# A change to a kernel

A Trainium2 kernel in raw Bass. Each change is traced through the code before it is run; then its result is given, and at the end why.

## The inputs

From the reference program:

~~~python
kernel_name = 'mk_adj_preln_d4_adj_r2_106a88'
~~~

The reference program's inputs, by name, type and shape:

~~~text
x: float32 [3327, 128]
adj: float32 [3327, 3327]
L0_gnn_W: float32 [128, 128]
L0_gnn_b: float32 [128]
L1_gnn_W: float32 [128, 128]
L1_gnn_a_l: float32 [4, 32]
L1_gnn_a_r: float32 [4, 32]
L2_gnn_gat_W: float32 [3, 128, 128]
L2_gnn_gat_a: float32 [3, 256, 1]
L2_gnn_edge_Wih: float32 [384, 128]
L2_gnn_edge_Whh: float32 [384, 128]
L2_gnn_edge_bih: float32 [384]
L2_gnn_edge_bhh: float32 [384]
L2_gnn_node_Wih: float32 [384, 128]
L2_gnn_node_Whh: float32 [384, 128]
L2_gnn_node_bih: float32 [384]
L2_gnn_node_bhh: float32 [384]
L3_gnn_W1: float32 [64, 128]
L3_gnn_W2: float32 [64, 64]
L3_gnn_W3: float32 [64, 128]
L3_gnn_U1: float32 [2, 128, 128]
L3_gnn_U2: float32 [2, 128, 128]
L3_gnn_ln_g: float32 [128]
L3_gnn_ln_b: float32 [128]
~~~

## The kernel

This version passes the check below. Parts that the changes do not touch are left out, as marked.

~~~python
import concourse.bass as bass
from concourse import mybir
from contextlib import ExitStack
F32 = mybir.dt.float32
BF16 = mybir.dt.bfloat16
ALU = mybir.AluOpType
ACT = mybir.ActivationFunctionType
X = mybir.AxisListType.X
ADD, SUB, MUL, MAX, MIN = ALU.add, ALU.subtract, ALU.mult, ALU.max, ALU.min
ds = bass.ds
P = 128
NODES = 3327
T = (NODES + P - 1) // P
NP = T * P
BANK = 512
NB = (NP + BANK - 1) // BANK
PER = BANK // P
BANKS = [(b, b * BANK, min(BANK, NP - b * BANK)) for b in range(NB)]
# ... lines 19 to 24 left out
WMAX = max(n for _, n in CHUNKS)
D_ATTN, STEPS, TOP_P = 64, 2, 0.9
# ... lines 27 to 31 left out
        self.engine, self.sem, self.base, self.k, self.i, self.per = engine, sem, 0, 0, None, 0
# ... lines 33 to 37 left out
        at = self.base + self.k
# ... lines 39 to 52 left out
        self.nc, self.ctx, self.d, self.out = nc, ctx, d, out
        self.names = {}
        self.counted = []
        sb = self.sb
        self.ps = ctx.enter_context(nc.psum_tensor("psum", [P, 8, BANK], F32))
        self.psf = self.ps[:, :, :].rearrange("p b c -> p (b c)")
        self.x = sb("x", [P, T, P])
        self.h = sb("h", [P, T, P])
        self.hT = sb("hT", [P, NP])
        self.ident = sb("ident", [P, P])
# ... lines 63 to 69 left out
    def sb(self, name, shape, dt=F32, ctx=None):
        return (ctx or self.ctx).enter_context(self.nc.sbuf_tensor(name, shape, dt))
    def sem(self, name, ctx):
        n = self.names[name] = self.names.get(name, 0) + 1
        handle = ctx.enter_context(self.nc.semaphore(f"{name}_{n}"))
        self.counted.append(handle)
        return handle
# ... lines 77 to 79 left out
        def _(pool):
            for handle in k.counted:
                pool.sem_clear(handle)
# ... lines 83 to 85 left out
def layer_norm(k, who, source=None, affine=None):
    nc, ctx = k.nc, ExitStack()
    source = k.x if source is None else source
    with ctx:
# ... lines 90 to 93 left out
        turned, taken_dve, taken_act = (k.sem(n, ctx) for n in ("ln_turned", "ln_taken_dve", "ln_taken_act"))
        own, own_act = k.sem("ln_dve", ctx), k.sem("ln_act", ctx)
        block = ctx.enter_context(nc.Block())
# ... lines 97 to 138 left out
        def _(pe):
            if affine:
                return
            pe.wait_ge(h_ready, 1)
            for b, c, w in BANKS:
                for t in range(c // P, (c + w) // P):
                    last = nc.tensor.transpose(k.psf[:, t * P:(t + 1) * P], k.h[:, t, :], k.ident[:, :])
                last.then_inc(turned, 1)
def propagate(k, source, who, ring=3, self_loops=False):
    nc, ctx = k.nc, ExitStack()
    first = 2
    assert (T - first) % ring == 0
    rounds = (T - first) // ring
    with ctx:
# ... lines 153 to 156 left out
        block = ctx.enter_context(nc.Block())
# ... lines 158 to 178 left out
        def _(pool):
            def pick(j, slot, before):
                if not isinstance(j, int) or j >= ring:
                    pool.wait_ge(used, j - (ring - 1))
                nc.gpsimd.tensor_copy(v[:, slot, :], source[:, ds(j, 1), :].rearrange("p o c -> p (o c)")).then_inc(picked, 1)
# ... lines 184 to 204 left out
def load_constants(k, c):
    nc, ctx = k.nc, ExitStack()
    ring = 4
    with ctx:
# ... lines 209 to 216 left out
        zeroed, ident_ready, blocks_zero, summed, own = (
            k.sem(n, ctx) for n in ("ident_zeroed", "ident_ready", "blocks_zero", "summed", "deg_dve"))
        block = ctx.enter_context(nc.Block())
        d = k.d
        first, rest = T % ring, T // ring
        @block.scalar
        def _(act):
            pairs = [(k.x[:, :, :], d["x"]), (k.diag[:, :], d["diag"])]
# ... lines 225 to 245 left out
        def _(pool):
            nc.gpsimd.memset(c["a_blocks"][:], 0.0).then_inc(blocks_zero, 1)
            nc.gpsimd.memset(k.ident[:], 0.0).then_inc(zeroed, 1)
            pool.wait_ge(zeroed, 1)
            nc.gpsimd.affine_select(out=k.ident[:], in_=k.ident[:], compare_op=ALU.not_equal, fill=1.0,
                                    base=0, pattern=[[-1, P]], channel_multiplier=1).then_inc(ident_ready, 1)
            pool.wait_ge(ident_ready, 1)
            pool.wait_ge(most_ready, 1)
            nc.gpsimd.partition_all_reduce(most_all[:, :], most[:, :], P, bass.bass_isa.ReduceOp.max
                                           ).then_inc(most_spread, 1)
# ... lines 256 to 291 left out
        block = ctx.enter_context(nc.Block())
        @block.sync
        def _(sp):
            for n in shapes:
                source = d[n].to_broadcast([P, rows[n]]) if n in rows else d[n]
                sp.dma_start(c[n][:], source).then_inc(arrived, 16)
            sp.wait_ge(arrived, 16 * len(shapes))
def layer0(k, c):
    nc, ctx = k.nc, ExitStack()
    with ctx:
        y = k.sb("l0_source", [P, T, P], ctx=ctx)
        dinv = k.sb("dinv", [P, T], ctx=ctx)
        with ExitStack() as inner:
            dp, root, own = (k.sem(n, inner) for n in ("l0_deg", "l0_root", "l0_own"))
# ... lines 306 to 319 left out
            def _(act):
                act.wait_ge(dp, 1)
                nc.scalar.activation(k.s2[:, :], k.s1[:, :], ACT.Sqrt).then_inc(root, 1)
        propagate(k, y, "l0")
        agg = k.sb("l0_agg", [P, NP], ctx=ctx)
        z = k.sb("l0_z", [P, T, P], ctx=ctx)
        with ExitStack() as inner:
            taken_dve, taken_act, made, own = (k.sem(n, inner) for n in ("l0_td", "l0_ta", "l0_made", "l0_dve"))
            block = inner.enter_context(nc.Block())
            @block.scalar
            def _(act):
                for b, col, w in BANKS[1::2]:
                    nc.scalar.copy(agg[:, col:col + w], k.psf[:, col:col + w]).then_inc(taken_act, 1)
            @block.tensor
            def _(pe):
                pe.wait_ge(taken_dve, len(BANKS[0::2]))
                pe.wait_ge(taken_act, len(BANKS[1::2]))
                for b, col, w in BANKS:
                    for t in range(col // P, (col + w) // P):
                        last = nc.tensor.matmul(k.psf[:, t * P:(t + 1) * P], agg[:, t * P:(t + 1) * P],
                                                c["w0T"][:, :], start=True, stop=True)
                    last.then_inc(made, 1)
# ... lines 342 to 364 left out
def layer1(k, c):
    nc, ctx = k.nc, ExitStack()
# ... lines 367 to 369 left out
    with ctx:
# ... lines 371 to 375 left out
        with ExitStack() as inner:
# ... lines 377 to 387 left out
            u_made, u_taken, wh_made, rmax_ready, rall_ready, shifted, tabled, wh_act, own = (
# ... lines 389 to 419 left out
            def _(pool):
                pool.wait_ge(rmax_ready, 1)
                nc.gpsimd.partition_all_reduce(rall[:, :], rmax[:, :], P, bass.bass_isa.ReduceOp.max).then_inc(rall_ready, 1)
                pool.wait_ge(rall_ready, 1)
# ... lines 424 to 457 left out
        with ExitStack() as inner:
            made, taken = k.sem("l1_lb_made", inner), k.sem("l1_lb_taken", inner)
            taken_dve = k.sem("l1_lb_taken_dve", inner)
            block = inner.enter_context(nc.Block())
            @block.tensor
            def _(pe):
                for h in range(H):
                    for b, col, w in BANKS:
                        if h:
                            pe.wait_ge(*((taken_dve, (h - 1) * 4 + b // 2 + 1) if b % 2 == 0 else
                                         (taken, (h - 1) * 3 + b // 2 + 1)))
                        nc.tensor.matmul(k.psf[:, col:col + w], ub[:, h, :], k.hT[:, col:col + w], start=True,
                                         stop=True).then_inc(made, 1)
            @block.scalar
            def _(act):
                for h in range(H):
                    for b, col, w in BANKS[1::2]:
                        act.wait_ge(made, h * NB + b + 1)
                        nc.scalar.copy(lb[:, h, col:col + w], k.psf[:, col:col + w]).then_inc(taken, 1)
            @block.vector
            def _(dve):
                for h in range(H):
                    for b, col, w in BANKS[0::2]:
                        dve.wait_ge(made, h * NB + b + 1)
                        nc.vector.tensor_copy(lb[:, h, col:col + w], k.psf[:, col:col + w]).then_inc(taken_dve, 1)
# ... lines 483 to 494 left out
        freed, signs_ready, g_ready, g_free, taken, sums_used, mins, exps, own, init = (
            k.sem("l1_" + n, ctx) for n in ("freed", "signs_ready", "g_ready", "g_free", "taken", "sums_used", "mins", "exps",
                                            "dve", "zeros"))
        block = ctx.enter_context(nc.Block())
# ... lines 499 to 512 left out
        def _(dve):
# ... lines 514 to 516 left out
            for ic, (i0, n) in enumerate(CHUNKS):
                w = n * P
                with dve.Fori(0, T // ring) as r:
                    link.enter(r, ring)
                    for u in range(ring):
                        j = r * ring + u
                        dve.wait_ge(loaded[u], (r + (ic * (T // ring) + 1)) * 16)
                        own_block = a[:, u, ds(diagonal_block(dve, j, i0, n, WMAX), P)]
# ... lines 525 to 604 left out
def to_features(k, source, dest, who):
    nc = k.nc
    with ExitStack() as ctx:
        turned, taken_dve, taken_act = (k.sem(f"tf_{n}", ctx) for n in ("turned", "taken_dve", "taken_act"))
        block = ctx.enter_context(nc.Block())
        @block.tensor
        def _(pe):
            for b, c, w in BANKS:
                for t in range(c // P, (c + w) // P):
                    last = nc.tensor.transpose(k.psf[:, t * P:(t + 1) * P], source[:, t, :], k.ident[:, :])
                last.then_inc(turned, 1)
        @block.vector
        def _(dve):
            for b, c, w in BANKS[0::2]:
                dve.wait_ge(turned, b + 1)
                nc.vector.tensor_copy(dest[:, c:c + w], k.psf[:, c:c + w]).then_inc(taken_dve, 1)
        @block.scalar
        def _(act):
            for b, c, w in BANKS[1::2]:
                act.wait_ge(turned, b + 1)
                nc.scalar.copy(dest[:, c:c + w], k.psf[:, c:c + w]).then_inc(taken_act, 1)
def spread_rows(k, columns, dest, who):
    nc = k.nc
    heads = dest.shape[1]
    with ExitStack() as ctx:
        made, taken_dve, taken_act = (k.sem(f"sr_{n}", ctx) for n in ("made", "taken_dve", "taken_act"))
        block = ctx.enter_context(nc.Block())
# ... lines 632 to 644 left out
        def _(dve):
            for h in range(heads):
                for b, c, w in BANKS[0::2]:
                    dve.wait_ge(made, h * NB + b + 1)
                    nc.vector.tensor_copy(dest[:, h, c:c + w], k.psf[:, c:c + w]).then_inc(taken_dve, 1)
        @block.scalar
        def _(act):
            for h in range(heads):
                for b, c, w in BANKS[1::2]:
                    act.wait_ge(made, h * NB + b + 1)
                    nc.scalar.copy(dest[:, h, c:c + w], k.psf[:, c:c + w]).then_inc(taken_act, 1)
def where_signed(k, engine, signed=True):
    flag = engine.value_load(k.signed[0:1, 0:1], min_val=0, max_val=1)
    return engine.If(flag > 0) if signed else engine.If(flag < 1)
def signed_sums(k, hs, not_ident, nsT, spT, smT):
    nc, ctx = k.nc, ExitStack()
    ring = 4
    with ctx:
# ... lines 663 to 668 left out
        ready, free, picked, taken_act, taken_dve, init, cleared = (
            k.sem("ss_" + n, ctx) for n in ("ready", "free", "picked", "taken_act", "taken_dve", "zeros", "cleared"))
        block = ctx.enter_context(nc.Block())
# ... lines 672 to 678 left out
        def _(sp):
            for ic, (i0, n) in enumerate(CHUNKS):
                def load(j, u, turn):
                    sp.wait_ge(free, j + (ic * T + 1))
                    sp.dma_start(a[:, u, 0:n * P], k.d["adjT"][ds(j * P, P), i0 * P:(i0 + n) * P]
                                 ).then_inc(loaded[u], 16)
                tiles_of(sp, ic, load)
        @block.gpsimd
        def _(pool):
            for ic in range(len(CHUNKS)):
                def pick(j, u, turn):
                    pool.wait_ge(free, j + (ic * T + 1))
                    nc.gpsimd.tensor_copy(hv[:, u, :], k.h[:, ds(j, 1), :].rearrange("p o c -> p (o c)")
                                          ).then_inc(picked, 1)
                tiles_of(pool, ic, pick)
# ... lines 694 to 719 left out
        def _(act):
            for ic, (i0, n) in enumerate(CHUNKS):
                act.wait_ge(free, (ic + 1) * T + ring)
                (_, col, hw) = halves(i0, n)[1]
                nc.scalar.copy(spT[:, col:col + hw], k.ps[:, 3, 0:hw])
                for b, (c0, col, hw) in zip((4, 5), halves(i0, n)):
                    last = nc.scalar.copy(smT[:, col:col + hw], k.ps[:, b, 0:hw])
                last.then_inc(taken_act, 1)
# ... lines 728 to 756 left out
def attention_logits(k, c, spT, smT, et, tau, top, yt):
    nc, ctx = k.nc, ExitStack()
    H = L2_HEADS
    with ctx:
# ... lines 761 to 766 left out
        made, taken, logits, ends_ready, spread, scaled, exped, own = (
            k.sem("al_" + n, ctx) for n in ("made", "taken", "logits", "ends", "spread", "scaled", "exped", "dve"))
        block = ctx.enter_context(nc.Block())
# ... lines 770 to 806 left out
        def _(pool):
            pool.wait_ge(ends_ready, 1)
            nc.gpsimd.partition_all_reduce(ends_all[:, :], ends[:, :], P, bass.bass_isa.ReduceOp.max
                                           ).then_inc(spread, 1)
        @block.scalar
        def _(act):
            act.wait_ge(scaled, 1)
            nc.scalar.activation(yt[:, :, :], yf[:, :, :], ACT.Exp).then_inc(exped, 1)
def row_guards(k, not_ident, yt, tau, top, guards):
    nc, ctx = k.nc, ExitStack()
    H, ring = L2_HEADS, 2
    R = T // ring
    with ctx:
# ... lines 820 to 826 left out
        ready, free, freed, clipped, logged, init, own = (
            k.sem("rg_" + n, ctx) for n in ("ready", "free", "freed", "clipped", "logged", "zeros", "dve"))
        block = ctx.enter_context(nc.Block())
        @block.sync
        def _(sp):
            for u in range(ring):
                sp.dma_start(a[:, u, :], k.d["adjT"][u * P:(u + 1) * P, :]).then_inc(loaded[u], 16)
            with sp.Fori(1, R) as r:
                for u in range(ring):
                    j = r * ring + u
                    sp.wait_ge(ready, j - (ring - 1))
                    sp.dma_start(a[:, u, :], k.d["adjT"][ds(j * P, P), :]).then_inc(loaded[u], 16)
        @block.vector
        def _(dve):
            link = Chain(dve, own)
            nc.vector.memset(zeros[:, :], 0.0).then_inc(init, 1)
            with dve.Fori(0, R) as r:
                link.enter(r, ring)
                for u in range(ring):
                    j = r * ring + u
                    dve.wait_ge(loaded[u], (r + 1) * 16)
                    own_block = a[:, u, ds(j * P, P)]
# ... lines 849 to 859 left out
        def _(act):
            act.wait_ge(clipped, 1)
            nc.scalar.activation(sums[:, :], sums[:, :], ACT.Ln).then_inc(logged, 1)
# ... lines 863 to 880 left out
def signed_attention(k, c, not_ident, neg_et, gb, es):
    nc, ctx = k.nc, ExitStack()
# ... lines 883 to 885 left out
    with ctx:
# ... lines 887 to 902 left out
        taken_act, taken_dve, projected, summed, init = (
            k.sem("sa_" + n, ctx) for n in ("taken_act", "taken_dve", "projected", "summed", "zeros"))
        block = ctx.enter_context(nc.Block())
# ... lines 906 to 923 left out
        def _(pool):
            for ic in range(len(CHUNKS)):
                def pick(s, m):
                    with pool.Fori(0, R) as r:
                        for u in range(ring):
                            j = r * ring + u
                            pool.wait_ge(m.free, j * H + (ic * T + 1) * H)
                            nc.gpsimd.tensor_copy(hv[:, u, :], k.h[:, ds(j, 1), :].rearrange("p o c -> p (o c)")
                                                  ).then_inc(m.picked, 1)
                chunk_passes(pool, ic, pick)
# ... lines 934 to 959 left out
        def _(dve):
# ... lines 961 to 966 left out
            for ic, (i0, n) in enumerate(CHUNKS):
                w = n * P
                def weigh(s, m):
                    compare, keep = signs[s]
                    link = chains[s]
                    with dve.Fori(0, R) as r:
                        link.enter(r, 2 * ring)
                        for u in range(ring):
                            j = r * ring + u
                            dve.wait_ge(m.loaded[u], (r + (ic * R + 1)) * 16)
                            own_block = a[:, u, ds(diagonal_block(dve, j, i0, n, WMAX), P)]
# ... lines 978 to 980 left out
                            for h in range(H):
                                dve.wait_ge(m.exped, j * H + (ic * T * H + h + 1))
                                product = nc.vector.tensor_tensor(wa[:, u, h, 0:w], q[:, u, h, 0:w], a[:, u, 0:w], MUL)
# ... lines 984 to 991 left out
                nc.vector.reciprocal(rden[:, :], rden[:, :]).then_inc(taken_dve, 1)
                dve.wait_ge(taken_dve, ic + 1)
                dve.wait_ge(projected, ic + 1)
                for h in range(H):
                    for i in range(n):
                        out, term = es[:, i0 + i, :], k.ps[:, i, h * P:(h + 1) * P]
                        scale = rden[:, h * WMAX + i:h * WMAX + i + 1]
# ... lines 999 to 1006 left out
        def _(pe):
            pe.wait_ge(init, 1)
            acc = dict(start=False, stop=False, skip_group_check=True)
            for ic, (i0, n) in enumerate(CHUNKS):
# ... lines 1011 to 1034 left out
                pe.wait_ge(taken_act, ic + 1)
                pe.wait_ge(taken_dve, ic + 1)
# ... lines 1037 to 1041 left out
def gru(k, inT, wih, whh, bih, bhh, who):
    nc, ctx = k.nc, ExitStack()
    groups = [(t, min(PER, T - t)) for t in range(0, T, PER)]
    RZ, IN, HN = slice(0, 2 * P), slice(2 * P, 3 * P), slice(3 * P, 4 * P)
    with ctx:
# ... lines 1047 to 1049 left out
        made, added, sig, mixed, tanh, own = (
            k.sem("gru_" + n, ctx) for n in ("made", "added", "sig", "mixed", "tanh", "dve"))
        block = ctx.enter_context(nc.Block())
        @block.tensor
        def _(pe):
            for g, (t0, n) in enumerate(groups):
# ... lines 1056 to 1063 left out
                last.then_inc(made, 1)
        @block.scalar
        def _(act):
            for g, (t0, n) in enumerate(groups):
                act.wait_ge(added, g + 1)
                nc.scalar.activation(gate[:, 0:n, RZ], gate[:, 0:n, RZ], ACT.Sigmoid).then_inc(sig, 1)
                act.wait_ge(mixed, g + 1)
                nc.scalar.activation(n_t[:, 0:n, :], n_t[:, 0:n, :], ACT.Tanh).then_inc(tanh, 1)
        @block.vector
        def _(dve):
# ... lines 1074 to 1077 left out
            for g, (t0, n) in enumerate(groups):
                dve.wait_ge(made, g + 1)
                b0 = (g % 2) * PER
                nc.vector.tensor_tensor(gate[:, 0:n, :], k.ps[:, b0:b0 + n, :],
                                        bias[:, :].unsqueeze(1).to_broadcast([P, n, 4 * P]), ADD).then_inc(added, 1)
# ... lines 1083 to 1085 left out
                nc.vector.tensor_tensor(n_t[:, 0:n, :], n_t[:, 0:n, :], gate[:, 0:n, IN], ADD).then_inc(mixed, 1)
# ... lines 1087 to 1092 left out
def layer2(k, c):
    nc = k.nc
    H = L2_HEADS
    with ExitStack() as ctx:
# ... lines 1097 to 1103 left out
        with ExitStack() as inner:
            spT = k.sb("l2_spT", [P, NP], ctx=inner)
            smT = k.sb("l2_smT", [P, NP], ctx=inner)
            hs = k.sb("l2_hs", [P, T, 3, P], BF16, ctx=inner)
            with ExitStack() as first:
                rest = k.sb("l2_rest", [P, T, P], ctx=first)
                own = k.sem("l2_dve", first)
                block = first.enter_context(nc.Block())
                @block.vector
                def _(dve):
                    link = Chain(dve, own)
                    link(nc.vector.tensor_scalar(not_ident[:, :], k.ident[:, :], -1.0, 1.0, MUL, ADD))
                    link(nc.vector.tensor_copy(rest[:, :, :], k.h[:, :, :]))
                    split_bf16(link, nc, [hs[:, :, n, :] for n in range(3)], rest[:, :, :])
# ... lines 1118 to 1121 left out
        with ExitStack() as inner:
            gb = k.sb("l2_gb", [P, H, NP], ctx=inner)
            spread_rows(k, lambda t, h: guards[:, t * H + h:t * H + h + 1], gb, "l2")
            signed_attention(k, c, not_ident, et, gb, es)
# ... lines 1126 to 1173 stand in the diff
        made, taken_dve, taken_act = (k.sem("qk_" + n, ctx) for n in ("made", "taken_dve", "taken_act"))
        block = ctx.enter_context(nc.Block())
        jobs = [(c["l3w1T"], xaT, q1T), (c["l3w3T"], xaT, kT), (c["l3w2T"], q1T, qT)]
        EVEN, ODD = len(BANKS[0::2]), len(BANKS[1::2])
        @block.tensor
        def _(pe):
            for n, (w, source, _) in enumerate(jobs):
                if n == 2:
                    pe.wait_ge(taken_dve, EVEN)
                    pe.wait_ge(taken_act, ODD)
                for b, col, wd in BANKS:
                    if n and b % 2 == 0:
                        pe.wait_ge(taken_dve, (n - 1) * EVEN + b // 2 + 1)
                    elif n:
                        pe.wait_ge(taken_act, (n - 1) * ODD + b // 2 + 1)
                    nc.tensor.matmul(k.psf[0:D_ATTN, col:col + wd], w[:], source[:, col:col + wd], start=True,
                                     stop=True).then_inc(made, 1)
        @block.vector
        def _(dve):
            for n, (_, _, dest) in enumerate(jobs):
                for b, col, wd in BANKS[0::2]:
                    dve.wait_ge(made, n * NB + b + 1)
                    nc.vector.tensor_copy(dest[:, col:col + wd], k.psf[0:D_ATTN, col:col + wd]).then_inc(taken_dve, 1)
        @block.scalar
        def _(act):
            for n, (_, _, dest) in enumerate(jobs):
# ... lines 1200 to 1220 stand in the diff
        reach, step, least, high, below, need, cut, flag = (
            small(n, 1) for n in ("reach", "step", "least", "high", "below", "need", "cut", "flag"))
        best, sums, sums2 = (small(n, 12) for n in ("best", "sums", "sums2"))
        hits = small("hits", 8)
        flag_row, open_rows = small("flag_row", P), small("open_rows", 1, mybir.dt.int32)
        neg_thr, neg_goal = small("neg_thr", SLOTS), small("neg_goal", SLOTS)
# ... lines 1227 to 1234 stand in the diff
        assert PAIRS == 3 + 2 * LOOPED
        def pairs(engine, body, chain=None, links=0):
            body(0, 0, 0)
            with engine.Fori(0, LOOPED) as n:
# ... lines 1239 to 1246 left out
        def has(i):
            return not isinstance(i, int) or 0 <= i < T
        def late(i, first):
            return not isinstance(i, int) or i >= first
        @block.sync
        def _(sp):
# ... lines 1253 to 1266 stand in the diff
                link = Chain(pool, own_pool)
                pool.wait_ge(exped, i + 1)
                link(nc.gpsimd.tensor_tensor(neg_goal[:, at], total[:, at], neg_share[:, :], MUL))
                nc.gpsimd.memset(neg_thr[:, at], -exp(-half_range[0])).then_inc(decided, 1)
                for n in range(SHARED):
                    before = r * (2 * SHARED) - 2 * SHARED + 2 * n
                    pool.wait_ge(passed, before + 1)
                    link(nc.gpsimd.tensor_tensor(count[:, :], signs[:, :], halves[:, :], MUL))
                    link(nc.gpsimd.tensor_scalar(product[:, :], count[:, :], NODES / 2, neg_thr[:, at], ADD, MUL))
                    pool.wait_ge(passed, before + 2)
                    link(nc.gpsimd.tensor_tensor(neg_reach[:, :], product[:, :], excess[:, :], SUB))
                    up, down = exp(half_range[n + 1]), exp(-half_range[n + 1])
                    link(nc.gpsimd.tensor_scalar(pstep[:, :], neg_reach[:, :], neg_goal[:, at], up - down, ALU.is_le,
                                                 MUL))
                    nc.gpsimd.tensor_scalar(neg_thr[:, at], pstep[:, :], down, neg_thr[:, at], ADD, MUL
                                            ).then_inc(decided, 1)
# ... lines 1283 to 1294 stand in the diff
        @block.tensor
        def _(pe):
# ... lines 1297 to 1305 stand in the diff
                for g, t0, n in groups:
                    if late(i, 1) or g >= 2:
                        pe.wait_ge(taken, i * NB + (g - 1))
                    for t in range(n):
                        last = nc.tensor.transpose(k.ps[:, TB + (slot * NB + g) % 2, t * P:(t + 1) * P],
                                                   p[:, slot, (t0 + t) * P:(t0 + t + 1) * P], k.ident[:, :])
                    last.then_inc(turned, 1)
                if late(i, 2):
                    pe.wait_ge(out_read, i - 1)
                for g, t0, n in groups:
                    pe.wait_ge(taken, i * NB + (g + 1))
                    for j in range(t0, t0 + n):
# ... lines 1318 to 1333 stand in the diff
        def _(act):
            def copy_logits(i, slot, banks=BANKS):
                for b, col, w in banks:
                    act.wait_ge(logits, i * NB + (b + 1))
# ... lines 1338 to 1344 stand in the diff
                    if g == 0 and late(i, 1):
                        act.wait_ge(multiplied, i)
                    nc.scalar.copy(pT[:, t0:t0 + n, :].rearrange("p t c -> p (t c)"),
                                   k.ps[:, TB + (slot * NB + g) % 2, 0:n * P]).then_inc(taken, 1)
            def exponentials(i, slot):
# ... lines 1350 to 1373 stand in the diff
                slot = (s + 2) % SLOTS
                at = slice(slot, slot + 1)
                for n in range(SHARED):
                    if has(a + 2):
                        act.wait_ge(exped, a + 3)
                        if late(r, 1) or n > 0:
                            act.wait_ge(passed, r * (2 * SHARED) + 2 * n)
                        act.wait_ge(decided, r * (SHARED + 1) + (n + 1))
                        nc.scalar.activation(junk[:, :], p[:, slot, 0:NODES], ACT.Sign, bias=neg_thr[:, at],
                                             accum_out=signs[:, 0:1]).then_inc(passed, 1)
                    take_over(2 * n)
                    if has(a + 2):
                        act.wait_ge(passed, r * (2 * SHARED) + (2 * n + 1))
                        nc.scalar.activation(junk[:, :], p[:, slot, 0:NODES], ACT.Relu, bias=neg_thr[:, at],
                                             accum_out=excess[:, 0:1]).then_inc(passed, 1)
                    take_over(2 * n + 1)
            pairs(act, pair)
            copy_turned(T - 1, (T - 1) % SLOTS)
        @block.vector
        def _(dve):
            link = Chain(dve, own)
            nc.vector.memset(p[:, :, NODES:NP], 0.0).then_inc(padded, 1)
            for buffer in (best, sums, sums2):
                link(nc.vector.memset(buffer[:, 0:4], 0.0))
            def largest(i, slot):
                dve.wait_ge(copied, i * NB + NB)
                link(nc.vector.reduce_max(top[:, slot:slot + 1], p[:, slot, 0:NODES], X))
                nc.vector.tensor_scalar(top[:, slot:slot + 1], top[:, slot:slot + 1], -1.0, None, MUL
                                        ).then_inc(topped, 1)
# ... lines 1403 to 1413 left out
            def pick_cut(i, slot):
# ... lines 1415 to 1428 left out
                nc.vector.tensor_scalar(flag[:, :], need[:, :], 0.0, None, ALU.is_le).then_inc(flagged, 1)
            def go_further(i, slot):
                at = slice(slot, slot + 1)
                dve.wait_ge(flag_moved, i * 16 + 16)
# ... lines 1433 to 1435 left out
                with dve.If(some > 0):
                    dve.sem_clear(further)
                    chain = Chain(dve, further)
                    search(chain, slot, range(SEARCH_ROUNDS, ALL_ROUNDS))
                    chain(nc.vector.tensor_scalar(cut[:, :], thr[:, at], exp(-half_range[ALL_ROUNDS]), None, MUL))
            def mask(i, slot):
                at = slice(slot, slot + 1)
                nc.vector.scalar_tensor_tensor(p[:, slot, 0:NODES], p[:, slot, 0:NODES], cut[:, 0:1],
                                               p[:, slot, 0:NODES], ALU.is_ge, MUL, accum_out=rden[:, at]
                                               ).then_inc(masked, 1)
                dve.wait_ge(masked, i + 1)
                link(nc.vector.tensor_tensor(rden[:, at], rden[:, at], least[:, :], MAX))
                link(nc.vector.reciprocal(rden[:, at], rden[:, at]))
            def read_out(i, slot):
# ... lines 1450 to 1459 stand in the diff
                    link(nc.vector.tensor_scalar(thr[:, s:s + 1], neg_thr[:, s:s + 1], -1.0, None, MUL))
                    search(link, s, range(SHARED, SEARCH_ROUNDS))
                else:
                    dve.wait_ge(exped, 1)
# ... lines 1464 to 1467 left out
                dve.wait_ge(exped, b + 1)
                begin(sb)
                link(nc.vector.memset(thr[:, sb:sb + 1], exp(-half_range[0])))
                search(link, sb, range(FILL))
                go_further(a, s)
                mask(a, s)
# ... lines 1474 to 1479 stand in the diff
                pick_cut(b, sb)
                read_out(a, s)
                if has(a + 4):
                    largest(a + 4, s)
                go_further(b, sb)
                mask(b, sb)
            A_LINKS = 2 + 3 * (SEARCH_ROUNDS - SHARED)
# ... lines 1487 to 1492 stand in the diff
    with ExitStack() as ctx:
        made = k.sem("ap_made", ctx)
        block = ctx.enter_context(nc.Block())
        @block.tensor
        def _(pe):
            for b, col, wd in BANKS:
                for t in range(col // P, (col + wd) // P):
                    last = nc.tensor.matmul(k.psf[:, t * P:(t + 1) * P], sourceT[:, t * P:(t + 1) * P], w, start=True,
                                            stop=True)
                last.then_inc(made, 1)
        @block.vector
        def _(dve):
            for b, col, wd in BANKS:
                dve.wait_ge(made, b + 1)
                zs = z[:, col // P:(col + wd) // P, :]
                nc.vector.tensor_tensor(zs, zs, k.psf[:, col:col + wd].rearrange("p (t c) -> p t c", c=P), ADD)
def layer3(k, c):
    nc = k.nc
    with ExitStack() as ctx:
# ... lines 1512 to 1546 stand in the diff
    with ctx:
        k = Kernel(nc, ctx, d, out)
        c = {n: k.sb(n + "_sb", list(s)) for n, s in dict(
# ... lines 1550 to 1567 left out
def store(k):
    nc = k.nc
    with ExitStack() as ctx:
        stored = k.sem("stored", ctx)
        block = ctx.enter_context(nc.Block())
        @block.sync
        def _(sp):
            sp.dma_start(k.out, k.x[:, :, :]).then_inc(stored, 16)
            sp.wait_ge(stored, 16)
def kernel(**inputs):
# ... lines 1578 to 1580 left out
    def packed(a):
        return np.ascontiguousarray(a.reshape(T, P, -1).transpose(1, 0, 2))
    g = {n: np.asarray(a) for n, a in inputs.items()}
    pad = NP - NODES
    adj = np.pad(g["adj"], ((0, pad), (0, pad)))
    row = lambda n: np.ascontiguousarray(g[n].reshape(1, -1))
    turn = lambda n: np.ascontiguousarray(g[n].T)
# ... lines 1588 to 1593 stand in the diff
        gat_w=side(g["L2_gnn_gat_W"]), gat_wT=side(g["L2_gnn_gat_W"].transpose(0, 2, 1)),
        gat_a=np.ascontiguousarray(g["L2_gnn_gat_a"].reshape(L2_HEADS, 2, P).transpose(2, 0, 1).reshape(P, -1)),
        ewihT=turn("L2_gnn_edge_Wih"), ewhhT=turn("L2_gnn_edge_Whh"), nwihT=turn("L2_gnn_node_Wih"),
# ... lines 1597 to 1599 left out
        u1T=side(g["L3_gnn_U1"].transpose(0, 2, 1)), u2T=side(g["L3_gnn_U2"].transpose(0, 2, 1)))
# ... lines 1601 to 1607 left out
    return np.ascontiguousarray(r.results[0]["out_x"].transpose(1, 0, 2).reshape(NP, P)[:NODES])
~~~

## The check

Each version is built for the chip and then run in the instruction-level simulator with its race detector on. The run must end, and the outputs must be finite and agree with the reference within bounds. A version can fail by a data race, a semaphore race, a deadlock, NaN or inf, wrong values, a read of memory that it has not written, or a refusal by the build. The simulator fills memory that was never written with NaN and refuses most reads of bytes that still belong to an earlier tile. The race detector takes semaphore waits and drains, with what follows from them, as order. Queue order serves between TensorE's matmuls and transposes, except in the row-tile case below; on another engine it does not order a compute instruction's write after an earlier compute instruction's read, whatever the distance. It also counts as data races, when nothing orders them, two engines on one PSUM bank and 32-partition quadrant, reads included; two matmuls from different row tiles of one tiling mode into one bank and quadrant; and two Pool instructions in which different Q7 cores both read or both write the same 16 partitions, the cores being counted from each operand's start partition. A wait on an engine's compute instruction covers its earlier compute instructions. Most reads of SBUF or PSUM bytes last written under another tensor's name are refused, padding included.

## Change 1, to the kernel above

~~~diff
--- before.py
+++ after.py
@@ -1126,48 +1126,6 @@
         gru(k, nsT, c["ewihT"], c["ewhhT"], c["ebih"], c["ebhh"], "edge")
         to_features(k, es, nsT, "l2")
         gru(k, nsT, c["nwihT"], c["nwhhT"], c["nbih"], c["nbhh"], "node")
-def random_walk(k, xf, rdeg, u1T, z, first):
-    nc = k.nc
-    with ExitStack() as ctx:
-        agg = k.sb(f"rw_agg_{first}", [P, NP], ctx=ctx)
-        taken_dve, taken_act, made, read = (
-            k.sem("rw_" + n, ctx) for n in ("taken_dve", "taken_act", "made", "read"))
-        block = ctx.enter_context(nc.Block())
-        pairs = [(t, min(2, T - t)) for t in range(0, T, 2)]
-        @block.scalar
-        def _(act):
-            for b, col, w in BANKS[1::2]:
-                nc.scalar.copy(agg[:, col:col + w], k.psf[:, col:col + w]).then_inc(taken_act, 1)
-        @block.tensor
-        def _(pe):
-            pe.wait_ge(taken_dve, len(BANKS[0::2]))
-            pe.wait_ge(taken_act, len(BANKS[1::2]))
-            for g, (t0, n) in enumerate(pairs):
-                if g >= 8:
-                    pe.wait_ge(read, g - 7)
-                for i in range(n):
-                    at = slice((t0 + i) * P, (t0 + i + 1) * P)
-                    for m, mat in enumerate((u1T, k.ident[:, :])):
-                        last = nc.tensor.matmul(k.ps[:, g % 8, (2 * i + m) * P:(2 * i + m + 1) * P], agg[:, at], mat,
-                                                start=True, stop=True)
-                last.then_inc(made, 1)
-        @block.vector
-        def _(dve):
-            for b, col, w in BANKS[0::2]:
-                nc.vector.tensor_copy(agg[:, col:col + w], k.psf[:, col:col + w]).then_inc(taken_dve, 1)
-            for g, (t0, n) in enumerate(pairs):
-                dve.wait_ge(made, g + 1)
-                for i in range(n):
-                    t = t0 + i
-                    scale = rdeg[:, t:t + 1]
-                    product = k.ps[:, g % 8, 2 * i * P:(2 * i + 1) * P]
-                    if first:
-                        nc.vector.tensor_scalar(z[:, t, :], product, scale, None, MUL)
-                    else:
-                        nc.vector.scalar_tensor_tensor(z[:, t, :], product, scale, z[:, t, :], MUL, ADD)
-                    last = nc.vector.tensor_scalar(xf[:, t, :], k.ps[:, g % 8, (2 * i + 1) * P:(2 * i + 2) * P], scale,
-                                                   None, MUL)
-                last.then_inc(read, 1)
 def queries_and_keys(k, c, xaT, q1T, qT, kT, who):
     nc = k.nc
     with ExitStack() as ctx:
@@ -1200,21 +1158,24 @@
                 for b, col, wd in BANKS[1::2]:
                     act.wait_ge(made, n * NB + b + 1)
                     nc.scalar.copy(dest[:, col:col + wd], k.psf[0:D_ATTN, col:col + wd]).then_inc(taken_act, 1)
-def top_p_attention(k, qT, kT, xa, out, who):
+def attend_and_walk(k, qT, kT, xa, out, xf, xf_out, rdeg, u1T, z, who):
     nc, ctx = k.nc, ExitStack()
     from math import exp
     half_range = [SEARCH_SPAN / 2 ** (n + 1) for n in range(ALL_ROUNDS + 1)]
     groups = [(g, g * PER, min(PER, T - g * PER)) for g in range(NB)]
-    LB, TB, OB = 0, 4, 6
+    LB, WB, TB, OB = 0, 3, 4, 6
+    AGG, BY_U1, TURNED_BACK = (slice(n * P, (n + 1) * P) for n in range(3))
     SLOTS, PAIRS = 4, T // 2
     SHARED, FILL = 12, 1
     MIDWAY = SEARCH_ROUNDS // 2
-    TURNED_B, LOGITS_B, TURNED_A, LOGITS_A = 0, 6, 10, 16
+    TURNED_B, WALKED_A, LOGITS_B, TURNED_A, WALKED_B, LOGITS_A = 0, 5, 6, 10, 15, 16
     with ctx:
         p = k.sb(f"ta_p_{who}", [P, SLOTS, NP], ctx=ctx)
         chosen = k.sb(f"ta_chosen_{who}", [P, NODES], ctx=ctx)
         junk = k.sb(f"ta_junk_{who}", [P, NODES], BF16, ctx=ctx)
         pT = k.sb(f"ta_pT_{who}", [P, T, P], ctx=ctx)
+        sumsT = k.sb(f"ta_sumsT_{who}", [P, P], ctx=ctx)
+        rows_of_adj = k.hT
         qs = k.sb(f"ta_q_{who}", [D_ATTN, 2, P], ctx=ctx)
         small = lambda name, n, dt=F32: k.sb(f"ta_{name}_{who}", [P, n], dt, ctx=ctx)
         top, total, goal, thr, rden = (small(n, SLOTS) for n in ("top", "total", "goal", "thr", "rden"))
@@ -1227,8 +1188,9 @@
         signs, excess, count, product, neg_reach, pstep, neg_share, halves = (small(n, 1) for n in (
             "signs", "excess", "count", "product", "neg_reach", "pstep", "neg_share", "halves"))
         names = ("padded", "q_ready", "logits", "copied", "topped", "exped", "masked", "turned", "taken", "multiplied",
-                 "out_read", "own", "own_pool", "passed", "decided", "flagged", "flag_moved", "further")
-        (padded, q_ready, logits, copied, topped, exped, masked, turned, taken, multiplied, out_read, own, own_pool,
+                 "out_read", "adj_loaded", "looped", "walked", "sums_taken", "walk_made", "walk_read", "own", "own_pool", "passed", "decided", "flagged", "flag_moved", "further")
+        (padded, q_ready, logits, copied, topped, exped, masked, turned, taken, multiplied, out_read, adj_loaded, looped, walked,
+         sums_taken, walk_made, walk_read, own, own_pool,
          passed, decided, flagged, flag_moved, further) = (k.sem("ta_" + n, ctx) for n in names)
         block = ctx.enter_context(nc.Block())
         LOOPED = (PAIRS - 3) // 2
@@ -1253,14 +1215,16 @@
             def move_flags(i):
                 sp.wait_ge(flagged, i + 1)
                 sp.dma_start(flag_row[0:1, :], flag[:, 0:1]).then_inc(flag_moved, 16)
-            with sp.Fori(0, T) as i:
+            def load_adj(i):
+                sp.dma_start(rows_of_adj[:, :], k.d["adj_tiles"][ds(i * P, P), :]).then_inc(adj_loaded, 16)
+            load_adj(0)
+            with sp.Fori(0, T - 1) as i:
                 move_flags(i)
+                sp.wait_ge(walked, i + 1)
+                load_adj(i + 1)
+            move_flags(T - 1)
         @block.gpsimd
         def _(pool):
-            def pick(i, slot):
-                if late(i, 2):
-                    pool.wait_ge(logits, i * NB - NB)
-                nc.gpsimd.tensor_copy(qs[:, slot % 2, :], qT[:, ds(i * P, P)]).then_inc(q_ready, 1)
             def decide(r, i, s):
                 at = slice(s, s + 1)
                 pool.sem_clear(own_pool)
@@ -1283,12 +1247,7 @@
             link = Chain(pool, own_pool)
             link(nc.gpsimd.memset(neg_share[:, :], -TOP_P))
             link(nc.gpsimd.memset(halves[:, :], 0.5))
-            for i in range(3):
-                pick(i, i)
             def pair(r, a, s):
-                for o in (3, 4):
-                    if has(a + o):
-                        pick(a + o, s + o)
                 if has(a + 2):
                     decide(r + 1, a + 2, (s + 2) % SLOTS)
             pairs(pool, pair)
@@ -1297,9 +1256,11 @@
             def make_logits(i, slot):
                 pe.wait_ge(q_ready, i + 1)
                 for b, col, w in BANKS:
-                    if late(i, 1) or b >= 4:
-                        pe.wait_ge(copied, i * NB + (b - 3))
-                    nc.tensor.matmul(k.ps[:, LB + (slot * NB + b) % 4, 0:w], qs[:, slot % 2, :], kT[:, col:col + w],
+                    if b >= 3:
+                        pe.wait_ge(copied, i * NB + (b - 2))
+                    elif b == 0 and late(i, 1):
+                        pe.wait_ge(copied, i * NB)
+                    nc.tensor.matmul(k.ps[:, LB + b % 3, 0:w], qs[:, slot % 2, :], kT[:, col:col + w],
                                      start=True, stop=True).then_inc(logits, 1)
             def turn_and_multiply(i, slot):
                 pe.wait_ge(masked, i + 1)
@@ -1318,16 +1279,34 @@
                         last = nc.tensor.matmul(k.ps[:, OB + slot % 2, 0:P], pT[:, j, :], xa[:, j, :], start=j == 0,
                                                 stop=j == T - 1)
                 last.then_inc(multiplied, 1)
+            def walk(i):
+                pe.wait_ge(looped, i + 1)
+                if late(i, 1):
+                    pe.wait_ge(walk_read, i)
+                for j in range(T):
+                    last = nc.tensor.matmul(k.ps[:, WB, AGG], xf[:, j, :], rows_of_adj[:, j * P:(j + 1) * P],
+                                            start=j == 0, stop=j == T - 1)
+                last.then_inc(walked, 1)
+            def end_walk(i):
+                pe.wait_ge(sums_taken, i + 1)
+                last = nc.tensor.matmul(k.ps[:, WB, BY_U1], sumsT[:, :], u1T, start=True, stop=True)
+                if xf_out is not None:
+                    last = nc.tensor.matmul(k.ps[:, WB, TURNED_BACK], sumsT[:, :], k.ident[:, :], start=True, stop=True)
+                last.then_inc(walk_made, 1)
             for i in range(3):
                 make_logits(i, i)
             def pair(r, a, s):
                 if late(a, 1):
                     turn_and_multiply(a - 1, (s - 1) % SLOTS)
+                walk(a)
                 if has(a + 3):
                     make_logits(a + 3, (s + 3) % SLOTS)
+                end_walk(a)
                 turn_and_multiply(a, s)
+                walk(a + 1)
                 if has(a + 4):
                     make_logits(a + 4, s)
+                end_walk(a + 1)
             pairs(pe, pair)
             turn_and_multiply(T - 1, (T - 1) % SLOTS)
         @block.scalar
@@ -1338,7 +1317,7 @@
                     if b == 0 and late(i, SLOTS):
                         act.wait_ge(turned, i * NB - (SLOTS - 1) * NB)
                     w = min(w, NODES - col)
-                    nc.scalar.copy(p[:, slot, col:col + w], k.ps[:, LB + (slot * NB + b) % 4, 0:w]).then_inc(copied, 1)
+                    nc.scalar.copy(p[:, slot, col:col + w], k.ps[:, LB + b % 3, 0:w]).then_inc(copied, 1)
             def copy_turned(i, slot, some=groups):
                 for g, t0, n in some:
                     act.wait_ge(turned, i * NB + (g + 1))
@@ -1350,24 +1329,42 @@
                 act.wait_ge(topped, i + 1)
                 nc.scalar.activation(p[:, slot, 0:NODES], p[:, slot, 0:NODES], ACT.Exp, bias=top[:, slot:slot + 1],
                                      accum_out=total[:, slot:slot + 1]).then_inc(exped, 1)
+            def take_sums(i):
+                act.wait_ge(walked, i + 1)
+                if late(i, 1):
+                    act.wait_ge(walk_made, i)
+                nc.scalar.copy(sumsT[:, :], k.ps[:, WB, AGG]).then_inc(sums_taken, 1)
+            def pick(i, slot):
+                nc.scalar.copy(qs[:, slot % 2, :], qT[:, ds(i * P, P)]).then_inc(q_ready, 1)
+            pick(0, 0)
+            pick(1, 1)
             act.wait_ge(padded, 1)
-            for i in range(3):
-                copy_logits(i, i)
+            copy_logits(0, 0)
+            pick(2, 2)
+            copy_logits(1, 1)
+            copy_logits(2, 2)
             exponentials(0, 0)
             def pair(r, a, s):
                 def take_over(step):
                     if 0 <= step - TURNED_B < 4 and late(a, 1):
                         n = 2 * (step - TURNED_B)
                         copy_turned(a - 1, (s - 1) % SLOTS, groups[n:n + 2])
+                    if step == WALKED_A:
+                        take_sums(a)
                     if 0 <= step - LOGITS_B < 3 and has(a + 3):
                         n = 2 * (step - LOGITS_B) + 1
                         copy_logits(a + 3, (s + 3) % SLOTS, BANKS[n if n > 1 else 0:n + 2])
                     if 0 <= step - TURNED_A < 4:
                         n = 2 * (step - TURNED_A)
                         copy_turned(a, s, groups[n:n + 2])
+                    if step == WALKED_B:
+                        take_sums(a + 1)
                     if 0 <= step - LOGITS_A < 3 and has(a + 4):
                         n = 2 * (step - LOGITS_A) + 1
                         copy_logits(a + 4, s, BANKS[n if n > 1 else 0:n + 2])
+                for o in (3, 4):
+                    if has(a + o):
+                        pick(a + o, s + o)
                 exponentials(a + 1, (s + 1) % SLOTS)
                 if has(a + 2):
                     exponentials(a + 2, (s + 2) % SLOTS)
@@ -1450,10 +1447,25 @@
                 dve.wait_ge(multiplied, i + 1)
                 nc.vector.tensor_scalar(out[:, ds(i, 1), :].rearrange("p o c -> p (o c)"), k.ps[:, OB + slot % 2, 0:P],
                                         rden[:, slot:slot + 1], None, MUL).then_inc(out_read, 1)
+            def add_loops(i):
+                dve.wait_ge(adj_loaded, i * 16 + 16)
+                own_block = rows_of_adj[:, ds(i * P, P)]
+                nc.vector.tensor_tensor(own_block, own_block, k.ident[:, :], ADD).then_inc(looped, 1)
+            def read_walk(i):
+                dve.wait_ge(walk_made, i + 1)
+                flat = lambda buffer: buffer[:, ds(i, 1), :].rearrange("p o c -> p (o c)")
+                scale = rdeg[:, ds(i, 1)]
+                last = nc.vector.scalar_tensor_tensor(flat(z), k.ps[:, WB, BY_U1], scale, flat(z), MUL, ADD)
+                if xf_out is not None:
+                    last = nc.vector.tensor_scalar(flat(xf_out), k.ps[:, WB, TURNED_BACK], scale, None, MUL)
+                last.then_inc(walk_read, 1)
             for i in range(3):
                 largest(i, i)
             def pair(r, a, s):
                 b, sb = a + 1, (s + 1) % SLOTS
+                if late(a, 1):
+                    read_walk(a - 1)
+                add_loops(a)
                 if late(a, 1):
                     dve.wait_ge(decided, r * (SHARED + 1))
                     begin(s)
@@ -1474,6 +1486,8 @@
                 if late(a, 1):
                     read_out(a - 1, (s - 1) % SLOTS)
                 search(link, sb, range(FILL, MIDWAY))
+                read_walk(a)
+                add_loops(b)
                 if has(a + 3):
                     largest(a + 3, (s + 3) % SLOTS)
                 search(link, sb, range(MIDWAY, SEARCH_ROUNDS))
@@ -1487,6 +1501,7 @@
             BOTH = 10 + 1 + 2
             B_LINKS = 2 + 3 * SEARCH_ROUNDS + 2
             pairs(dve, pair, link, 2 * (A_LINKS + B_LINKS + 2 * BOTH))
+            read_walk(T - 1)
             read_out(T - 1, (T - 1) % SLOTS)
 def add_product(k, sourceT, w, z, who):
     nc = k.nc
@@ -1512,35 +1527,28 @@
         z = k.sb("l3_z", [P, T, P], ctx=ctx)
         rdeg = k.sb("l3_rdeg", [P, T], ctx=ctx)
         xf = k.sb("l3_xf", [P, T, P], ctx=ctx)
+        xa = k.sb("l3_xa", [P, T, P], ctx=ctx)
         with ExitStack() as inner:
             own = k.sem("l3_own", inner)
             block = inner.enter_context(nc.Block())
             @block.vector
             def _(dve):
                 link = Chain(dve, own)
+                nc.vector.tensor_copy(z[:, :, :], k.h[:, :, :])
                 link(nc.vector.tensor_scalar(rdeg[:, :], k.deg[:, :], 1.0, None, ADD))
                 link(nc.vector.reciprocal(rdeg[:, :], rdeg[:, :]))
-        for n in range(STEPS):
-            propagate(k, xf if n else k.h, f"walk{n}", self_loops=True)
-            random_walk(k, xf, rdeg, c["u1T"][:, n * P:(n + 1) * P], z, n == 0)
-        xa, new = k.h, xf
-        for n in range(STEPS):
+        assert STEPS == 2
+        for n, (old, new, walked, walked_on) in enumerate(((k.h, xa, k.h, xf), (xa, k.h, xf, None))):
             with ExitStack() as inner:
-                qT = k.sb(f"l3_qT{n}", [D_ATTN, NP], ctx=inner)
-                kT = k.sb(f"l3_kT{n}", [D_ATTN, NP], ctx=inner)
+                keys_queries = k.sb(f"l3_keys_queries{n}", [2 * D_ATTN, NP], ctx=inner)
+                kT, qT = keys_queries[0:D_ATTN, :], keys_queries[D_ATTN:2 * D_ATTN, :]
                 with ExitStack() as first:
                     q1T = k.sb(f"l3_q1T{n}", [D_ATTN, NP], ctx=first)
                     queries_and_keys(k, c, k.hT, q1T, qT, kT, n)
-                if n == 0:
-                    with ExitStack() as first:
-                        block = first.enter_context(nc.Block())
-                        @block.vector
-                        def _(dve):
-                            nc.vector.tensor_tensor(z[:, :, :], z[:, :, :], k.h[:, :, :], ADD)
-                top_p_attention(k, qT, kT, xa, new, n)
+                at = slice(n * P, (n + 1) * P)
+                attend_and_walk(k, qT, kT, old, new, walked, walked_on, rdeg, c["u1T"][:, at], z, n)
             to_features(k, new, k.hT, f"l3{n}")
-            add_product(k, k.hT, c["u2T"][:, n * P:(n + 1) * P], z, n)
-            xa, new = new, xa
+            add_product(k, k.hT, c["u2T"][:, at], z, n)
         layer_norm(k, "l3_out", source=z, affine=(c["ln_g"], c["ln_b"]))
 def build(nc, d, out, upto=9):
     ctx = ExitStack()
@@ -1588,6 +1596,7 @@
     side = lambda a: np.ascontiguousarray(np.concatenate(list(a), axis=1))
     arrays = dict(
         x=packed(np.pad(g["x"], ((0, pad), (0, 0)))), adj=adj, adjT=np.ascontiguousarray(adj.T),
+        adj_tiles=adj.reshape(T, P, T, P).transpose(0, 3, 2, 1).reshape(NP, NP),
         diag=packed(np.diagonal(adj)).reshape(P, T),
         w0T=turn("L0_gnn_W"), b0=row("L0_gnn_b"), w1=g["L1_gnn_W"], w1T=turn("L1_gnn_W"),
         a_l=g["L1_gnn_a_l"].reshape(-1, 1), a_r=g["L1_gnn_a_r"].reshape(-1, 1),
~~~

### Trace

1. Hunks in order.
- `random_walk` removed, with its block and `rw_` semaphores.
- `attend_and_walk`: logits use banks 0 to 2, `WB` = 3, `TB` 4 and 5, `OB` 6 and 7; new `sumsT`; `rows_of_adj` is `k.hT`.
- Six new semaphores.
- SP: `load_adj` into `k.hT`; Pool loses `pick`.
- PE: `make_logits` uses `b % 3` with new waits; `walk`, `end_walk` on bank 3.
- ACT: `take_sums`, `pick` moved here, `copy_logits` bank index.
- DVE: `add_loops`, `read_walk`.
- `layer3`: new `xa`, `z` seeded from `k.h`, `kT` and `qT` share one 128-partition tensor.
- Host: `adj_tiles`.

2. Numbers: T = 26, NP = 3328, NB = 7, last bank 256 wide, PAIRS = 13, a = 0, 2, ..., 24.

3. SBUF per partition during attention. One [P, NP] fp32 tensor is 13312 B. `x`, `h`, `hT`, `z`, `xf`, `xa`, `keys_queries`: 93184. `p` 53248, `chosen` 13308, `junk` 6654, `pT` 13312, `qs` 1024, `sumsT` 512, `ident` 512: total 181754 plus the small tensors and unprinted constants. Before, `qT` and `kT` each took 13312; now `xa` replaces one of them. Growth is 512 B.

4. Logit banks. Tile i, block b writes bank `b % 3`. For b = 3, `copied >= 7i + 1` means block 0 was copied; b = 6 needs 7i + 4, block 3, bank 0. Correct. For b = 0 of tile i, `copied >= 7i` covers all of tile i − 1, so blocks 1 and 2 are free too. ACT copies tiles in order 0, 1, 2, a+3, a+4, matching the count. While PE writes one bank, ACT reads another.

5. Does `pick` on ACT overwrite `qs` while PE still reads it? The Pool wait on `logits` is gone. `pick(2, 2)` follows `copy_logits(0, 0)`, whose last wait is `logits >= 7`, so tile 0's matmuls on slot 0 are done. Pair a = 0: `pick(3)` writes slot 1, last read for tile 1; `pick(4)` writes slot 0, last read for tile 2; `copy_logits(2, 2)` waited `logits >= 21`. Pair a = 2: `pick(5)`, `pick(6)` follow the copies of tiles 3 and 4 in the previous pair, `logits >= 35`. The same waits also order each pick after the previous write of that slot, through `q_ready`. Parity: `(s + 3) % 2` equals `((s + 3) % 4) % 2`. Closed.

6. `qT` on partitions 64 to 127. It is written by `tensor_copy`/`copy` from `k.psf[0:D_ATTN]` and read by `pick` into `qs` at partitions 0 to 63. Both are quadrant-aligned 64-partition shifts with one input; the compiler's start-partition comparison in the Trainium skill, VectorE: DVE Perf Modes, concerns several SBUF inputs. That page also treats an instruction covering partitions 64 to 127 as normal. `kT` and `qs` both start at 0, so the matmul's row tile matches. Moving `pick` off Pool avoids Q7 cores crossing partitions. All NP columns of both halves are written under one name. A builder refusal of the shift cannot be excluded from the printed lines.

7. `k.hT` ring of one. `load_adj(0)` follows the `queries_and_keys` block, the last reader of `hT`; order rests on the block boundary. `load_adj(i + 1)` waits `walked >= i + 1`; `walk(i)` waited `looped >= i + 1`, so the DVE add is also finished. `add_loops(i)` waits `adj_loaded >= 16i + 16`, with one such DMA in flight at a time. `to_features` rewrites `hT` after the block. `d["adj_tiles"]` is declared in left-out lines.

8. Bank 3. `walk(i)` waits `walk_read >= i`, which is raised by the last DVE read of tile i − 1 and covers the earlier one. `take_sums(i)` waits `walked >= i + 1`; `end_walk(i)` waits `sums_taken >= i + 1`; `read_walk(i)` waits `walk_made >= i + 1`. PE, ACT, PE, DVE take turns. `sumsT` overwrite waits `walk_made >= i`. By the Trainium skill, PSUM — Partial Sum Buffer, `start=True` clears bits and leaves data: `BY_U1` survives the `TURNED_BACK` matmul, and `AGG` restarts at j = 0 with no other group open in that bank during its accumulation.

9. Deadlock, pair a = 0. DVE: `add_loops(0)` raises `looped` = 1; PE `walk(0)`; ACT `take_sums(0)` at step 5. PE `make_logits(3)` stops at b = 3 until ACT's step 6 copies, which follow step 5. `end_walk(0)` passes. DVE `mask(0)` needs `flag_moved`; SP moves flag 0 before waiting on `walked`. DVE `read_walk(0)` passes; `add_loops(1)` needs `load_adj(1)`, issued after flag 0 and `walked >= 1`. PE `turn_and_multiply(0)` needs `mask(0)` and ACT steps 10 to 13; `walk(1)` then needs `looped` = 2, raised before `largest(3)`. `read_out(0)` comes later. ACT step 15 takes sums, steps 16 to 18 copy tile 4, `end_walk(1)` passes, `largest(4)` passes.

10. Pair a = 2. DVE `read_walk(1)` needs only `end_walk(1)`. `add_loops(2)` needs SP past `move_flags(1)`, flagged in `pick_cut(1)` of the previous pair. PE `turn_and_multiply(1)` needs ACT steps 0 to 3; ACT first runs `exponentials(3)`, `(4)`, whose `topped` came in the previous pair, and the Sign passes need only Pool. `walk(2)` then passes. `read_out(1)` follows `mask(2)`, with `multiplied` = 2 already raised. No cycle.

11. Last pair a = 24. `take_over` still runs without `has(26)`, so `take_sums(24)`, `(25)` happen. SP's loop ends at i = 24 with `load_adj(25)`, then `move_flags(25)`. `read_walk(25)` follows the loop. The new DVE instructions use no `link`, so the chain counts stand.

12. DVE neighbours. `read_walk` writes tile i of `z` and `xf`, once each; `z` was seeded in an earlier block, where the unlinked copy precedes linked instructions whose wait covers it. In step 0 `xf` = `k.h` is only read and `xf_out` = `xf`; in step 1 `xf` is read, `out` = `k.h` is written, `xa` is read. No alias. All 26 tiles of `xf` and `xa` are written in step 0. `scale = rdeg[:, ds(i, 1)]` is a pointer scalar at a register offset inside the loop; the Trainium skill does not say whether that is refused. One PSUM tensor input per instruction, fp32 throughout.

13. Values. `adj_tiles[i*P + q, j*P + p]` = adj[i*P + p, j*P + q]. The matmul gives AGG[c, p] = sum over q of xf[jP + q, c] · adj[iP + p, jP + q], the feature-major row aggregate. The identity goes to block j = i. `BY_U1` = sumsT.T @ u1T and `TURNED_BACK` = sumsT.T, both scaled by `rdeg`, as in `random_walk`. The orientation in `propagate` is left out. `z` = h + walks + U2 terms, the same sum in another order. Padded rows of `k.h` meet zero adjacency columns; they were read by the old walk over all T tiles as well, and their writers are unprinted.

14. Weighing. No printed line shows a race, cycle or wrong index. The riskiest new accesses are `pick` overwriting `qs`, closed by `act.wait_ge(logits, ...)` in `copy_logits`, and bank 3, closed by `pe.wait_ge(walk_read, i)`. The remaining risk is a build refusal for the partition shift or the register-offset scalar. The forecast is a pass.

Verdict before the run: it passes the check (chance of passing: 66 in 100).

### Result

The version passed the check.

## Why change 1 passed

A near version failed with a data race:

~~~text
RaceCondition: Serialization hazard (Pool instruction with Q7 core 0 reading SBUF partitions 64-79 then Pool instruction with Q7 core 4 reading SBUF partitions 64-79): the earlier instruction is Pool instruction #253 and engine Pool is only synchronized with Pool instructions through #251 when the current instruction issues; two Q7 cores both reading, or both writing, the same 16 SBUF partitions at the same time can corrupt data and hang the Pool engine (seen on trn2 hardware). Make the Pool engine wait for the earlier instruction's completion before it issues the current one.
Earlier instruction:
[cut]
~~~

From that version to this one:

~~~diff
--- before.py
+++ after.py
@@ -1226,8 +1226,4 @@
         @block.gpsimd
         def _(pool):
-            def pick(i, slot):
-                if late(i, 2):
-                    pool.wait_ge(logits, i * NB - NB)
-                nc.gpsimd.tensor_copy(qs[:, slot % 2, :], qT[:, ds(i * P, P)]).then_inc(q_ready, 1)
             def decide(r, i, s):
                 at = slice(s, s + 1)
@@ -1252,10 +1248,5 @@
             link(nc.gpsimd.memset(neg_share[:, :], -TOP_P))
             link(nc.gpsimd.memset(halves[:, :], 0.5))
-            for i in range(3):
-                pick(i, i)
             def pair(r, a, s):
-                for o in (3, 4):
-                    if has(a + o):
-                        pick(a + o, s + o)
                 if has(a + 2):
                     decide(r + 1, a + 2, (s + 2) % SLOTS)
@@ -1344,7 +1335,13 @@
                     act.wait_ge(walk_made, i)
                 nc.scalar.copy(sumsT[:, :], k.ps[:, WB, AGG]).then_inc(sums_taken, 1)
+            def pick(i, slot):
+                nc.scalar.copy(qs[:, slot % 2, :], qT[:, ds(i * P, P)]).then_inc(q_ready, 1)
+            pick(0, 0)
+            pick(1, 1)
             act.wait_ge(padded, 1)
-            for i in range(3):
-                copy_logits(i, i)
+            copy_logits(0, 0)
+            pick(2, 2)
+            copy_logits(1, 1)
+            copy_logits(2, 2)
             exponentials(0, 0)
             def pair(r, a, s):
@@ -1366,4 +1363,7 @@
                         n = 2 * (step - LOGITS_A) + 1
                         copy_logits(a + 4, s, BANKS[n if n > 1 else 0:n + 2])
+                for o in (3, 4):
+                    if has(a + o):
+                        pick(a + o, s + o)
                 exponentials(a + 1, (s + 1) % SLOTS)
                 if has(a + 2):
~~~

The weakest place is `qT = keys_queries[D_ATTN:2 * D_ATTN, :]`, which now starts at partition 64. The rule comes from the message and the check: two Pool instructions in which different Q7 cores read the same 16 partitions need a wait or an explicit drain between them, and cores are counted from each operand's start partition. The hazard is real on trn2.

In the near version `pick` was still `nc.gpsimd.tensor_copy(qs[...], qT[:, ds(i * P, P)])`, so core 0 read partitions 64-79. The later instruction is likely `nc.gpsimd.tensor_tensor(neg_goal[:, at], total[:, at], neg_share[:, :], MUL)` in `decide`. Its 128-partition operands start at 0, so core 4 reads 64-79. The only wait in `decide` before it is `pool.wait_ge(exped, i + 1)`, which does not cover the picks just issued. In the original kernel `qT` started at partition 0, so both instructions mapped cores alike.

This version issues `pick` as `nc.scalar.copy`, and Pool no longer reads `qT`. The dropped wait on `logits` is replaced by placement. `pick(2, 2)` follows `copy_logits(0, 0)`, whose `act.wait_ge(logits, i * NB + (b + 1))` reaches 7. The picks of pair a = 0 follow `logits >= 21`. No run with an earlier placement is shown.

The trace in hindsight. Steps 5 and 6 decided it. Step 6 gave the Pool cause loosely, as "crossing partitions"; the hazard is cores 0 and 4 both reading partitions 64-79 in two unordered instructions. Step 6 is false in "That page also treats an instruction covering partitions 64 to 127": the passage is in the Trainium skill's DVE page on scalar operands and state across instructions. The counts hold, 181754 B included. The result settles, for build and simulator only, the partition shift, the scalar `rdeg[:, ds(i, 1)]` and the `adj_tiles` orientation. Steps 7, 12 and 13 rested on left-out lines: `adj_tiles` declaration, `Chain`, `propagate`.

To carry over. When two tensors are packed into one and a view comes to start at partition 64, check every Pool instruction that reads it against neighbouring Pool instructions whose operands start at 0. When a copy moves to another engine, find the wait that now guards its destination slot.
